# A change to a kernel

A Trainium2 kernel in raw Bass. Each change is traced through the code before it is run; then its result is given, and at the end why.

## The inputs

The reference program's inputs, by name, type and shape:

~~~text
x: float32 [8, 128, 512]
ctx_4096: float32 [8, 128, 512]
mask_1x1xSxS2_bk0: bool [1, 1, 128, 128]
mask_Bx1x4096_ff1: float32 [8, 1, 512]
g_xattn: float32 [2]
g_ffn: float32 [2]
L0_xattn_Wq: float32 [512, 4096]
L0_xattn_Wk: float32 [512, 1024]
L0_xattn_Wv: float32 [512, 1024]
L0_xattn_Wo: float32 [4096, 512]
L0_ffn_W_base: float32 [512, 512]
L0_ffn_b_base: float32 [512]
L0_ffn_lora_A: float32 [16, 8, 512]
L0_ffn_lora_B: float32 [16, 512, 8]
L0_ffn_router_W: float32 [16, 512]
L0_ffn_router_b: float32 [16]
L0_ffn_domain_prior: float32 [16]
L0_ffn_active: int32 [4]
L1_xattn_Wq: float32 [64, 128]
L1_xattn_bq: float32 [64]
L1_xattn_Wk: float32 [64, 128]
L1_xattn_bk: float32 [64]
L1_xattn_Wv: float32 [64, 128]
L1_xattn_bv: float32 [64]
L1_xattn_Wo: float32 [128, 64]
L1_xattn_bo: float32 [128]
L1_ffn_W_gate: float32 [512, 8]
L1_ffn_b_gate: float32 [8]
L1_ffn_W_e: float32 [8, 512, 512]
L1_ffn_b_e: float32 [8, 512]
~~~

## The kernel

This version passes the check below. Parts that the changes do not touch are left out, as marked.

~~~python
from contextlib import ExitStack
import concourse.bass as bass
from concourse import mybir
F32 = mybir.dt.float32
F32R = mybir.dt.float32r
U8 = mybir.dt.uint8
I32 = mybir.dt.int32
U32 = mybir.dt.uint32
ALU = mybir.AluOpType
ACT = mybir.ActivationFunctionType
AX = mybir.AxisListType
P = 128
B = 8
D = 512
KT = D // P
N = B * P
KV = 8
G = 4
# ... lines 19 to 25 left out
E1 = H1 * DH
VA = E1 + H1
PATCH = D // P
EX = 8
# ... lines 30 to 33 left out
VN = PATCH * VA
CREDIT = 4
INV_SQRT_DH = float(1.0 / DH**0.5)
HG = H1 // 2
PARTS = 3 * HG * DH
MASKED = 2818572288.0
def flamingo_gated_two_layers(nc, x, ctx, ctx_t, mask_tq, mask_b, g_xattn, g_ffn, wq0, wk0, wv0, wo0,
# ... lines 41 to 43 left out
    with ExitStack() as stack:
# ... lines 45 to 50 left out
        def sb(name, shape, dt=F32):
            size = 4
            for n in shape[1:]:
                size *= n
            if dt is U8:
                size //= 4
            at = place[0]
            place[0] = at + (size + 31) // 32 * 32
            assert place[0] <= base + ARENA, (name, place[0] - base)
            return nc.alloc_sbuf_tensor_at(name, shape, dt, offset=at)
        def over(name, shape):
            at = place[0]
            raw = sb(name, shape)
            place[0] = at
# ... lines 65 to 69 left out
        xt = nc.alloc_sbuf_tensor_at("xt", [P, KT, N], F32, offset=at_xt)
        at_h = place[0]
        h = sb("h", [P, 2, D])
        ident = sb("ident", [P, P])
# ... lines 74 to 79 left out
        tanh_g = sb("tanh_g", [P, 4])
# ... lines 81 to 88 left out
        denom_inv = sb("denom_inv", [P, 2, G])
        iota = sb("iota", [P, ET])
        active_i = sb("active_i", [P, 4], I32)
        active_f = sb("active_f", [P, 4])
        count = sb("count", [P, 5, ET])
        prior_b = sb("prior_b", [P, ET])
        prior_e = sb("prior_e", [P, ET])
        log_prior = sb("log_prior", [P, ET])
        rb = sb("rb", [P, ET])
        absent = sb("absent", [P, ET])
        absent2 = sb("absent2", [P, ET])
        route_1 = sb("route_1", [P, ET])
        route_bias = sb("route_bias", [P, ET])
        wqk1 = sb("wqk1", [P, P])
        wv1 = sb("wv1", [P, E1])
        wo1 = sb("wo1", [E1 + 1, P])
# ... lines 105 to 111 stand in the diff
        at_1 = place[0]
        ct_hi = sb("ct_hi", [P, KT, N], F32R)
        ct_lo = sb("ct_lo", [P, KT, N], F32R)
        wq_hi = sb("wq_hi", [P, KT, D], F32R)
        wq_raw = over("wq_raw", [P, KT, D])
        wq_lo = sb("wq_lo", [P, KT, D], F32R)
        wk_hi = sb("wk_hi", [P, KT, P], F32R)
        wk_raw = over("wk_raw", [P, KT, P])
        wk_lo = sb("wk_lo", [P, KT, P], F32R)
        wv_hi = sb("wv_hi", [P, KT, 2 * P], F32R)
        wv_raw = over("wv_raw", [P, KT, 2 * P])
        wv_lo = sb("wv_lo", [P, KT, 2 * P], F32R)
        at_2 = place[0]
        wo_raw = sb("wo_raw", [P, G, D])
        wo_hi = sb("wo_hi", [P, G, D], F32R)
        wo_lo = sb("wo_lo", [P, G, D], F32R)
# ... lines 128 to 168 left out
        r_d = sb("r_d", [P, 3, D])
        at_h2 = place[0]
        h2 = sb("h2", [P, 2, D])
        gl = sb("gl", [P, B, EX])
# ... lines 173 to 189 left out
        both = sb("both", [P, B])
# ... lines 191 to 206 left out
        place[0] = at_h2
        gx_lo = sb("gx_lo", [P, 2, KT, P], F32R)
        place[0] = at_xt
        rows_in = sb("rows_in", [P, 3, D])
        hot = sb("hot", [P, B * TOP, P], F32R)
        tile_hot = sb("tile_hot", [P, B * TOP, NC], F32R)
        be_b = sb("be_b", [P, EX, D])
        assert place[0] <= at_xt + 8 * KT * N
        place[0] = at_1 + 24 * KT * D + 7680
        q3 = sb("q3", [P, 2, 2, D], F32R)
        k3 = sb("k3", [P, 2, D], F32R)
        qk_hi = sb("qk_hi", [P, D], F32R)
        keep = sb("keep", [P, 2, D])
        p_w = sb("p_w", [P, 2, D])
        v_pad = sb("v_pad", [P, 2 * H1 * VN + E1 + H1])
# ... lines 222 to 228 stand in the diff
        pen = sb("pen", [B, PATCH, HG, P])
        qk_raw = sb("qk_raw", [P, D])
        qk_lo = sb("qk_lo", [P, D], F32R)
        place[0] = at_1 + 16 * KT * D
        s_max = sb("s_max", [P, 2, 4])
        s_sub = sb("s_sub", [P, 2, D])
        p_t = sb("p_t", [P, 2, D])
        o_inv = sb("o_inv", [P, 2, PATCH * H1])
        o_n = sb("o_n", [P, 2, PATCH * E1])
        assert place[0] <= at_1 + 24 * KT * D
        place[0] = at_xt
        k_blk = sb("k_blk", [P, 2, 2, PATCH, HG, P], F32R)
        assert place[0] <= at_xt + 8 * KT * N
        ps = stack.enter_context(nc.psum_tensor("ps", [P, 8, 512], F32))
        h_rows = nc.dram_tensor("h_rows", (N, D), F32).ap()
# ... lines 244 to 249 left out
        h_ok, ht_mm, hth_ok, htl_ok = sem("h_ok"), sem("ht_mm"), sem("hth_ok"), sem("htl_ok")
# ... lines 251 to 263 left out
        maskb_in, kz_ok, va_ok = sem("maskb_in"), sem("kz_ok"), sem("va_ok")
        hc_ok, keep_ok, pen_ok, pen_raw = sem("hc_ok"), sem("keep_ok"), sem("pen_ok"), sem("pen_raw")
# ... lines 266 to 270 left out
        wo1_ok, ot_mm, ot_ev = sem("wo1_ok"), sem("ot_mm"), sem("ot_ev")
# ... lines 272 to 281 left out
        weh_ok, wel_ok, gate_mm, sel_ok, rank_ok = (sem("weh_ok"), sem("wel_ok"), sem("gate_mm"),
                                                           sem("sel_ok"), sem("rank_ok"))
        y2_mm, td_ok, r_ok, x4_ok, out_done = sem("y2_mm"), sem("td_ok"), sem("r_ok"), sem("x4_ok"), sem("out_done")
        PAD = 2 * H1 * VN + E1 + H1
# ... lines 286 to 290 left out
        def heads(t):
            return t.rearrange("p (a c) -> p a c", a=4)
        def bcast(t, n):
            return t.unsqueeze(1).to_broadcast([t.shape[0], n, t.shape[-1]])
# ... lines 295 to 299 left out
        def _(sp):
# ... lines 301 to 320 left out
            late = [
                (diag[:, :], c_diag), (lower[:, :, :], c_lower),
                (wqk1[:, :], wqk1t), (bqk[:, :], bqk1),
                (wv1[:, :], wv1t), (wo1[0:E1, :], wo1t), (bv1_b[:, :], bv1.unsqueeze(0).to_broadcast([P, E1])),
                (wo1[E1:E1 + 1, :], bo1.unsqueeze(0)), (wg[:, :, :], wgate.rearrange("(k p) e -> p k e", p=P)),
# ... lines 326 to 334 left out
                    sp.wait_ge(vp_mm, CREDIT + 2 * g)
                    load_wv(g // 2)
                sp.wait_ge(wo_lo_ok, CREDIT + G * g)
                load_wo(g)
                sp.wait_ge(qp_mm, CREDIT + 8 * g)
                load_wq(g)
            sp.wait_ge(qp_mm, CREDIT + 8 * KV)
            sp.dma_start(ar_raw[:, :, 0:P], lora_a_t.rearrange("(k p) n -> p k n", p=P)).then_inc(ar_in, 16)
            sp.dma_start(ar_raw[:, :, P:ZR], router_t.rearrange("(k p) n -> p k n", p=P)).then_inc(ar_in, 16)
            sp.dma_start(wb_raw[:, :, :], wbase_t.rearrange("(k p) n -> p k n", p=P)).then_inc(wb_in, 16)
            sp.dma_start(lb[:, :], lora_b).then_inc(lb_in, 16)
            sp.dma_start(bb[:, :], bbase.unsqueeze(0).to_broadcast([P, D])).then_inc(lb_in, 16)
            sp.wait_ge(x1_ok, CREDIT + B * KV)
            def load_ctx(b, j):
                sp.dma_start(ctx_s[:, j, :], ctx[b]).then_inc(ctxs_in[j], 16)
            load_ctx(0, 0)
# ... lines 351 to 357 stand in the diff
            def stack(b):
                j = b % 2
                half = HG * DH
                sp.wait_ge(qkh_ok, CREDIT + b + 1)
                if b >= 1:
                    sp.wait_ge(kb_ok, CREDIT + H1 * b)
                for n, part in ((0, qk_hi), (2, qk_hi), (1, qk_lo)):
                    if n == 1:
                        sp.wait_ge(qkl_ok, CREDIT + b + 1)
                    for g in range(2):
                        rows = slice(E1 + g * half, E1 + (g + 1) * half)
                        sp.dma_start(k3[n * half:(n + 1) * half, g, :].bitcast(F32), part[rows, :].bitcast(F32)).then_inc(k3_in[g], 16)
                if b == 0:
                    sp.wait_ge(pen_ok, CREDIT + 3)
                if b >= 2:
                    sp.wait_ge(s2_mm, CREDIT + H1 * (b - 1))
                for g in range(2):
                    rows = slice(g * half, (g + 1) * half)
                    for n, part in enumerate((qk_hi, qk_hi, qk_lo)):
                        sp.dma_start(q3[n * half:(n + 1) * half, j, g, :].bitcast(F32), part[rows, :].bitcast(F32)).then_inc(q3_in[j], 16)
                    sp.dma_start(k_blk[PARTS:PARTS + 1, j, g, :, :, :].bitcast(F32),
                                 pen[b:b + 1, :, :, :]).then_inc(pen_in[j], 16)
            stack(0)
            stack(1)
# ... lines 382 to 387 stand in the diff
                    load_expert(b - 2)
            sp.wait_ge(ot_mm, CREDIT + B)
            for e in range(FIRST, EX):
                load_expert(e)
            def keep_rows(b):
                sp.wait_ge(h_ok, CREDIT + 2 * B + b + 1)
                sp.dma_start(h_rows[b * P:(b + 1) * P, :], (h if b % 4 < 2 else h2)[:, b % 2, :]).then_inc(hrow_out, 16)
            sp.wait_ge(gelu_ok, CREDIT + B)
            sp.dma_start(route[:, :], c_route[:, P:]).then_inc(route_in, 16)
            sp.dma_start(tri_raw[:, :], c_route[:, 0:P]).then_inc(route_in, 16)
            for b in range(B):
                keep_rows(b)
            sp.wait_ge(gate_mm, CREDIT + B)
            sp.dma_start(be_b[:, :, :], be.unsqueeze(0).to_broadcast([P, EX, D])).then_inc(be_in, 16)
            yv = y_rows[0:TOP * N].rearrange("(k b p) d -> p b k d", k=TOP, b=B)
# ... lines 403 to 423 left out
        def _(gp):
            start_counts(gp, (ones_ok, eps_ok, rstd_ok, wkl_ok, wvl_ok, wql_ok, wo_lo_ok, rope_ok, wbl_ok, x2_ok, kz_ok,
# ... lines 426 to 430 left out
            gp.wait_ge(ones_ok, CREDIT + 3)
            def row_scale(n, b, j):
                gp.wait_ge(aggr_ok, CREDIT + B * n + b + 1)
                nc.gpsimd.tensor_tensor(var_eps[:, j:j + 1], mean_var[:, j, 1:2], ln_eps[:, :], ALU.add).then_inc(eps_ok, 1)
                nc.gpsimd.tensor_copy(mean[:, bass.ds(b, 1)], mean_var[:, j, 0:1])
                gp.wait_ge(eps_ok, CREDIT + B * n + b + 1)
# ... lines 437 to 439 left out
            def wk_split(g):
                gp.wait_ge(wkh_ok, CREDIT + g + 1)
                lo_part(wk_lo[:, :, :], wk_raw[:, :, :], wk_hi[:, :, :], wkl_ok)
            def wv_split(p):
                gp.wait_ge(wvh_ok, CREDIT + p + 1)
                lo_part(wv_lo[:, :, :], wv_raw[:, :, :], wv_hi[:, :, :], wvl_ok)
            def wq_split(g, k):
                gp.wait_ge(wqh_ok, CREDIT + KT * g + k + 1)
                lo_part(wq_lo[:, k, :], wq_raw[:, k, :], wq_hi[:, k, :], wql_ok)
            def wo_split(g, k):
                gp.wait_ge(wo_hi_ok, CREDIT + G * g + k + 1)
                lo_part(wo_lo[:, k, :], wo_raw[:, k, :], wo_hi[:, k, :], wo_lo_ok)
            def rope_sum(g, r):
                gp.wait_ge(rot_ok, CREDIT + 10 * g + r + 1)
                if r < 2:
                    dst = k_t[:, r * HALF:(r + 1) * HALF]
                else:
                    half, head = divmod(r - 2, G)
                    dst = q_t[:, head, half * HALF:(half + 1) * HALF]
                nc.gpsimd.tensor_tensor(dst, rot_a[:, r % 2, :], rot_b[:, r % 2, :], ALU.add).then_inc(rope_ok, 1)
            def group(g, p, odd, last=False):
# ... lines 461 to 464 left out
                if last:
                    for b in range(B):
                        row_scale(1, b, b % 2)
                        gp.wait_ge(wbh_ok, CREDIT + min(b, KT) + 1)
# ... lines 469 to 492 left out
            with gp.Fori(0, PAIRS - 1) as p:
# ... lines 494 to 497 left out
            def ones_columns():
                gp.wait_ge(va_ok, CREDIT + PADS)
                for j in range(2):
                    ones_at = v_pad[:, j * H1 * VN + E1:j * H1 * VN + E1 + H1 * (VN + 1)].rearrange("p (n c) -> p n c", c=VN + 1)
                    nc.gpsimd.memset(ones_at[:, :, 0:VN].rearrange("p n (a w) -> p n a w", w=VA)[:, :, :, 0:1], 1.0).then_inc(va_ok, 1)
            def mixed(b, j):
                gp.wait_ge(tb_ok, CREDIT + b + 1)
                nc.gpsimd.tensor_tensor(X[:, b, :], X[:, b, :], t_b[:, j, :], ALU.add).then_inc(x2_ok, 1)
            def remainder(b):
                gp.wait_ge(qkh_ok, CREDIT + b + 1)
                lo_part(qk_lo[:, :], qk_raw[:, :], qk_hi[:, :], qkl_ok)
            def keys(b, first=0, end=H1):
                for u in range(first, end):
                    patch, g = divmod(u, 2)
                    if u < 2:
                        gp.wait_ge(k3_in[g], 48 * b + 48)
                    if b >= 2:
                        gp.wait_ge(s2_mm, CREDIT + H1 * (b - 2) + u + 1)
                    nc.gpsimd.tensor_tensor(k_blk[0:PARTS, b % 2, g, patch, :, :], bcast(k3[0:PARTS, g, patch * P:(patch + 1) * P].bitcast(F32), HG),
                                            diag[0:PARTS, 0:HG].unsqueeze(2).to_broadcast([PARTS, HG, P]), ALU.mult).then_inc(kb_ok, 1)
            gp.wait_ge(late_in, 16 * N_LATE)
# ... lines 519 to 525 left out
                if b == B - 4:
                    ones_columns()
                    keys(0, 0, KT)
                if b == B - 3:
                    keys(0, KT, H1)
                if b == B - 2:
                    remainder(1)
            row_scale(2, B - 2, 0)
            row_scale(2, B - 1, 1)
            for b in range(1, B):
                keys(b)
                if b + 1 < B:
                    remainder(b + 1)
            def expert_lo(e, k):
                gp.wait_ge(weh_ok, CREDIT + 4 * e + k + 1)
                lo_part(w_lo[:, e, k, :], w_raw[e][:, k, :], w_hi[:, e, k, :], wel_ok)
# ... lines 542 to 547 stand in the diff
                masked(b)
                if b == B - 1:
                    nc.gpsimd.memset(ones_r[:, :].bitcast(F32), 1.0).then_inc(kz_ok, 1)
                row_scale(3, b - 2, b % 2)
            row_scale(3, B - 2, 0)
            row_scale(3, B - 1, 1)
            for n in range(2 * KT, 4 * KT):
                expert_lo(n // KT, n % KT)
            def fetch_rows(i):
                if i >= 3:
                    gp.wait_ge(tr_mm, CREDIT + i - 2)
                nc.gpsimd.indirect_dma_start(rows_in[:, i % 3, :], None, h_rows[:, :],
                                             bass.IndirectOffsetOnAxis(gather_i[:, i:i + 1], 0)).then_inc(rows_ok[i % 3], 16)
            def put_rows(i):
                gp.wait_ge(r_ok, CREDIT + i + 1)
                nc.gpsimd.indirect_dma_start(y_rows[:, :], bass.IndirectOffsetOnAxis(scatter_i[:, i:i + 1], 0),
                                             r_d[:, i % 3, :], None).then_inc(y_out[i % 3], 16)
            gp.wait_ge(hrow_out, 16 * B)
            gp.wait_ge(slot_ok, CREDIT + 19)
            for i in range(3):
                fetch_rows(i)
            gp.wait_ge(slot_ok, CREDIT + 22)
# ... lines 570 to 576 left out
        def _(ac):
            small = [
                (ident[:, :], c_ident), (cos[:, :], c_cos), (sin[:, :], c_sin), (mask8[:, :], mask_tq),
# ... lines 580 to 589 left out
            start_counts(ac, (ot_ev, gates_ok, hth_ok, cth_ok, wkh_ok, wvh_ok, wqh_ok, wo_hi_ok, v_ok, th_ok, ex_ok, ah_ok, wbh_ok,
                              lge_ok, zt_ok, qkh_ok, p_ok, pt_ok, gelu_ok, weh_ok, r_ok, gh_ok))
            def hi_part(dst, raw, done):
                nc.scalar.activation(dst, raw, ACT.Copy).then_inc(done, 1)
# ... lines 594 to 608 left out
            def values(p, t, bank=0):
                ac.wait_ge(vp_mm, CREDIT + 4 * p + t + 1)
                nc.scalar.activation(v_ones[:, 2 * t:2 * t + 2, :, 0:P], ps[:, bank + t % 2, :].rearrange("p (b s n) -> p b s n", b=2, s=2),
                                     ACT.Copy, scale=tanh_g[:, 0:1]).then_inc(v_ok, 1)
            def ctx_split(half):
                ac.wait_ge(ctxt_in[half], 16)
                cols = slice(half * HALF, (half + 1) * HALF)
                for k in range(KT):
                    hi_part(ct_hi[:, k, cols], q_t[:, k, cols], cth_ok)
            def row_hi_first(b):
                ac.wait_ge(ht_mm, CREDIT + b + 1)
                nc.scalar.activation(xt_hi[:, :, b * P:(b + 1) * P], heads(ps[:, 4 + b % 2, :]), ACT.Copy).then_inc(hth_ok, 1)
# ... lines 621 to 626 left out
            nc.scalar.activation(tanh_g[:, :], gates[:, :], ACT.Tanh).then_inc(gates_ok, 1)
# ... lines 628 to 643 left out
            def group(g, p, odd, last=False, first=False):
# ... lines 645 to 649 left out
                def weights(b):
                    bank = ps[:, 2 + b % 2, :]
                    ac.wait_ge(s_mm, CREDIT + B * g + b + 1)
                    nc.scalar.activation(bank, bank, ACT.Tanh, scale=LOGIT_SCALE / CAP).then_inc(th_ok, 1)
                    ac.wait_ge(th_ok, CREDIT + B * g + b + 1)
                    nc.scalar.activation(bank, bank, ACT.Exp, scale=CAP).then_inc(ex_ok, 1)
                weights(0)
                weights(1)
                for b in range(B):
# ... lines 659 to 664 left out
                    nc.scalar.activation(at_hi[:, b % 2, :], ps[:, 6, :], ACT.Copy).then_inc(ah_ok, 1)
# ... lines 666 to 679 left out
            def row_hi(b, j):
# ... lines 681 to 683 left out
                nc.scalar.activation(ht_hi[:, j, :], ps[:, j, :], ACT.Copy).then_inc(hth_ok, 1)
# ... lines 685 to 687 left out
                group(2 * p, p, False)
                group(2 * p + 1, p, True)
            group(KV - 2, PAIRS - 1, False)
            group(KV - 1, PAIRS - 1, True, last=True)
            def round_qk(b):
                ac.wait_ge(qk_ev, CREDIT + b + 1)
                if b >= 1:
                    for g in range(2):
                        ac.wait_ge(k3_in[g], 48 * b)
                    ac.wait_ge(q3_in[1 - b % 2], 48 * (b + b % 2))
                hi_part(qk_hi[:, :], qk_raw[:, :], qkh_ok)
            def zeros(b):
                size = PAD // PADS
                if b == 0:
                    ac.wait_ge(x1_ok, CREDIT + B * KV)
# ... lines 703 to 708 stand in the diff
                ac.wait_ge(lgm_ok, CREDIT + b + 1)
                nc.scalar.activation(lg_e[:, j, :], lg[:, j, :], ACT.Exp, bias=lg_max[:, j:j + 1]).then_inc(lge_ok, 1)
                ac.wait_ge(zt_mm, CREDIT + b + 1)
                nc.scalar.activation(z_wt[:, j, :], ps[:, 6, 0:P], ACT.Copy).then_inc(zt_ok, 1)
            for b in range(B):
                if b == B - 3:
                    round_qk(0)
                if b == B - 1:
                    round_qk(1)
                mix(b, b % 2, b < B - 1)
                zeros(b)
            def turned(b, u):
                ac.wait_ge(pt_mm, CREDIT + 8 * b + u + 1)
                ac.wait_ge(pv2_mm, CREDIT + 8 * b + u - 1)
                nc.scalar.activation(p_t[:, u % 2, :], ps[:, 4 + u % 2, :], ACT.Copy).then_inc(pt_ok, 1)
            def out_turned(b, j):
                ac.wait_ge(ot_mm, CREDIT + b + 1)
                nc.scalar.activation(o_t[0:E1, b, :], ps[0:E1, 6 + j, :], ACT.Copy).then_inc(ot_ev, 1)
            def batch(b, j, first=False, more=True):
                for u in range(H1):
                    ac.wait_ge(sb_ok, CREDIT + 8 * b + u + 1)
                    ac.wait_ge(pt_mm, CREDIT + 8 * b + u - 1)
                    nc.scalar.activation(p_w[:, u % 2, :], s_sub[:, u % 2, :], ACT.Exp, scale=INV_SQRT_DH).then_inc(p_ok, 1)
                    if u >= 1:
                        turned(b, u - 1)
                    elif not first:
                        turned(b - 1, H1 - 1)
                    if u == 4 and not first:
                        out_turned(b - 1, 1 - j)
                    if more and u == 3:
                        round_qk(b + 2)
            batch(0, 0, first=True)
            for b in range(1, B):
                batch(b, b % 2, more=b + 2 < B)
            def expert_hi(e, k):
# ... lines 744 to 752 stand in the diff
                gelu(b)
            ac.wait_ge(ot_mm, CREDIT + B)
            nc.scalar.activation(o_t[0:E1, B - 1, :], ps[0:E1, 7, :], ACT.Gelu).then_inc(gelu_ok, 1)
# ... lines 756 to 761 stand in the diff
            for n in range(4 * KT, EX * KT):
                expert_hi(n // KT, n % KT)
            def rows_hi(i):
                ac.wait_ge(tr_mm, CREDIT + i + 1)
                ac.wait_ge(y2_mm, CREDIT + i - 1)
                nc.scalar.activation(gx_hi[:, i % 2, :, :], heads(ps[:, i % 2, :]), ACT.Copy).then_inc(gh_ok, 1)
            def relu(i):
                ac.wait_ge(td_ok, CREDIT + i + 1)
                if i >= 3:
                    ac.wait_ge(y_out[i % 3], 16 * (i // 3))
                nc.scalar.activation(r_d[:, i % 3, :], ps[:, 4 + i % 4, :], ACT.Relu, scale=1.0 / TOP).then_inc(r_ok, 1)
            rows_hi(0)
            for i in range(NT):
                if i + 1 < NT:
                    rows_hi(i + 1)
                relu(i)
        @block.vector
        def _(ve):
            start_counts(ve, (wo1_ok, ctl_ok, prep_v, cap_ok, stat_ok, aggr_ok, h_ok, htl_ok, rot_ok, e_ok, rec_ok, at_ok, al_ok,
# ... lines 781 to 789 left out
            def normalise(b, j, done, rows=h):
                nc.vector.tensor_scalar(rows[:, j, :], X[:, b, :], mean[:, bass.ds(b, 1)], rstd[:, bass.ds(b, 1)],
                                        ALU.subtract, ALU.mult).then_inc(done, 1)
            def ctx_lo(half):
                cols = slice(half * HALF, (half + 1) * HALF)
                for k in range(KT):
                    ve.wait_ge(cth_ok, CREDIT + KT * half + k + 1)
# ... lines 797 to 820 left out
            nc.vector.tensor_scalar(absent[:, :], count[:, 4, :], 0.5, BIG, ALU.is_gt, ALU.mult).then_inc(prep_v, 1)
            def rotate(g, r):
# ... lines 823 to 828 left out
                nc.vector.tensor_tensor(heads(rot_a[:, r % 2, :]), heads(bank), bcast(cos[:, :], 4), ALU.mult)
                nc.vector.tensor_tensor(heads(rot_b[0:64, r % 2, :]), heads(bank[64:128, :]), bcast(sin[64:128, :], 4), ALU.mult)
                nc.vector.tensor_tensor(heads(rot_b[64:128, r % 2, :]), heads(bank[0:64, :]), bcast(sin[0:64, :], 4),
                                        ALU.mult).then_inc(rot_ok, 1)
            def turned(n, b, bank):
                ve.wait_ge(hth_ok, CREDIT + B * n + b + 1)
                nc.vector.tensor_tensor(xt_lo[:, :, b * P:(b + 1) * P], heads(ps[:, bank, :]),
# ... lines 836 to 865 left out
            nc.vector.tensor_scalar(cap[:, :], ps[:, 7, 0:P], 0.5, TINY, ALU.is_lt, ALU.mult).then_inc(prep_v, 1)
            ve.wait_ge(prep_v, CREDIT + step + 5)
            nc.vector.scalar_tensor_tensor(cap[:, :], maskf[:, :], BIG, cap[:, :], ALU.mult, ALU.add).then_inc(cap_ok, 1)
# ... lines 869 to 876 left out
            def mixed(b, j):
                ve.wait_ge(y_mm, CREDIT + b + 1)
                ve.wait_ge(x2_ok, CREDIT + b - 1)
                nc.vector.scalar_tensor_tensor(t_b[:, j, :], ps[:, 4 + j, :], tanh_g[:, 2:3], bbg[:, :], ALU.mult, ALU.add).then_inc(tb_ok, 1)
            def mix(b, j, first=False, last=False):
# ... lines 882 to 888 left out
                nc.vector.tensor_tensor_reduce(out=lg_n[:, j, :], in0=lg_e[:, j, :], in1=count[:, 4, :], scale=1.0, scalar=0.0,
                                               op0=ALU.mult, op1=ALU.add, accum_out=lg_sum[:, j:j + 1]).then_inc(lgs_ok, 1)
# ... lines 891 to 893 left out
                nc.vector.tensor_scalar(alpha[:, j, :], lg_n[:, j, :], lg_inv[:, j:j + 1], 2.0, ALU.mult, ALU.mult).then_inc(al2_ok, 1)
                ve.wait_ge(al2_ok, CREDIT + b + 1)
                nc.vector.tensor_tensor(z_w[:, j, :].rearrange("p (e r) -> p e r", e=ET),
                                        ps[:, 2 + j, 0:P].rearrange("p (e r) -> p e r", e=ET),
                                        alpha[:, j, :].unsqueeze(2).to_broadcast([P, ET, RANK]), ALU.mult).then_inc(zw_ok, 1)
# ... lines 899 to 902 left out
            def group(g, last=False):
                def mask(b):
                    ve.wait_ge(ex_ok, CREDIT + B * g + b + 1)
                    ve.wait_ge(pv_mm, CREDIT + B * g + b - 1)
                    nc.vector.tensor_tensor(heads(e_w[:, b % 2, :]), heads(ps[:, 2 + b % 2, :]), bcast(cap[:, :], G),
                                            ALU.min).then_inc(e_ok, 1)
                def scale(b):
# ... lines 910 to 915 left out
                    nc.vector.tensor_tensor(attn[:, b % 2, :].rearrange("p (a c n) -> p a c n", a=2, c=2), o[:, :, :, 0:P],
                                            inv.unsqueeze(3).to_broadcast([P, 2, 2, P]), ALU.mult).then_inc(at_ok, 1)
# ... lines 918 to 932 left out
                scale(0)
# ... lines 934 to 936 left out
                for b in range(1, B):
                    scale(b)
# ... lines 939 to 957 left out
            nc.vector.tensor_scalar(bbg[:, :], bb[:, :], tanh_g[:, 2:3], None, ALU.mult).then_inc(bbg_ok, 1)
# ... lines 959 to 965 left out
            def evict(b, j, bank=0):
# ... lines 967 to 969 left out
                nc.vector.scalar_tensor_tensor(qk_raw[:, :], ps[:, bank, :], bqk[:, 0:1], keep[:, j, :], ALU.add, ALU.mult).then_inc(qk_ev, 1)
            def values(b, j):
                ve.wait_ge(vc_mm, CREDIT + b + 1)
                blocks = v_pad[:, j * H1 * VN:j * H1 * VN + H1 * (VN + DH)].rearrange("p (n c) -> p n c", c=VN + DH)
                nc.vector.tensor_tensor(blocks[:, :, 0:VN].rearrange("p n (a w) -> p n a w", w=VA)[:, :, :, 0:DH],
                                        ps[:, 1, 0:PATCH * E1].rearrange("p (a h d) -> p h a d", a=PATCH, h=H1),
                                        bv1_b[:, :].rearrange("p (h d) -> p h d", h=H1).unsqueeze(2).to_broadcast([P, H1, PATCH, DH]),
                                        ALU.add).then_inc(cv_ok, 1)
            def row_max(b, u):
                ve.wait_ge(s2_mm, CREDIT + 8 * b + u + 1)
                nc.vector.tensor_reduce(s_max[:, u % 2, :], heads(ps[:, 2 + u % 2, :]), AX.X, ALU.max).then_inc(mx_ok, 1)
            def less_max(b, u):
                ve.wait_ge(mx_ok, CREDIT + 8 * b + u + 1)
                ve.wait_ge(p_ok, CREDIT + 8 * b + u - 1)
                nc.vector.tensor_tensor(heads(s_sub[:, u % 2, :]), heads(ps[:, 2 + u % 2, :]),
                                        s_max[:, u % 2, :].unsqueeze(2).to_broadcast([P, 4, P]), ALU.subtract).then_inc(sb_ok, 1)
            def over_sums(b, j):
                o = ps[:, 6 + j, 0:VN].rearrange("p (a w) -> p a w", w=VA)
                ve.wait_ge(pv2_mm, CREDIT + 8 * b + 8)
                nc.vector.reciprocal(o_inv[:, j, :].rearrange("p (a h) -> p a h", a=PATCH), o[:, :, E1:VA]).then_inc(oi_ok, 1)
                ve.wait_ge(oi_ok, CREDIT + b + 1)
                nc.vector.tensor_tensor(o_n[:, j, :].rearrange("p (a h d) -> p a h d", a=PATCH, h=H1),
                                        o[:, :, 0:E1].rearrange("p a (h d) -> p a h d", h=H1),
                                        o_inv[:, j, :].rearrange("p (a h) -> p a h", a=PATCH).unsqueeze(3).to_broadcast([P, PATCH, H1, DH]),
                                        ALU.mult).then_inc(on_ok, 1)
# ... lines 995 to 999 left out
                        if first is None or not first:
                            ve.wait_ge(qk_mm, CREDIT + b + 1)
                        rows(b + 2, j, h)
                    if u == 1 and more:
                        kept(b + 2, j)
                    if first and u in (1, 2):
                        row_stats(2, B - 3 + u, (B - 3 + u) % 2, x2_ok)
                    if u == 2 and not first:
                        over_sums(b - 1, 1 - j)
                    if u == 3 and more:
                        evict(b + 2, j)
                    if u == 6 and not last:
                        values(b + 1, 1 - j)
            mix(1, 1)
            for b in range(2, B):
# ... lines 1015 to 1021 stand in the diff
                    ve.wait_ge(pen_ok, CREDIT + 2)
# ... lines 1023 to 1029 stand in the diff
                    evict(0, 0, 7)
                    rows(1, 1, p_w)
                    kept(1, 1)
                if b == B - 3:
                    evict(1, 1, 7)
            mixed(B - 1, 1)
            ve.wait_ge(va_ok, CREDIT + PADS + 2)
            values(0, 0)
            batch(0, 0, first=True)
            for b in range(1, B):
                batch(b, b % 2, more=b + 2 < B, last=b == B - 1)
            over_sums(B - 1, 1)
            def attended(b, j):
                ve.wait_ge(c2_mm, CREDIT + b + 1)
                nc.vector.tensor_tensor(X[:, b, :], ps[:, 2 + j, :], X[:, b, :], ALU.add).then_inc(x3_ok, 1)
                row_stats(3, b, j, x3_ok)
# ... lines 1046 to 1049 left out
                    ve.wait_ge(hrow_out, 16 * 4)
                normalise(b, j, h_ok, h if b % 4 < 2 else h2)
            def expert_lo(n):
                ve.wait_ge(weh_ok, CREDIT + n + 1)
                e, k = divmod(n, KT)
                nc.vector.tensor_tensor(w_lo[:, e, k, :], w_raw[e][:, k, :], w_hi[:, e, k, :].bitcast(F32), ALU.subtract).then_inc(wel_v, 1)
            attended(0, 0)
            attended(1, 1)
            for b in range(2, B):
                attended(b, b % 2)
                final_rows(b - 2, b % 2)
            final_rows(B - 2, 0)
            final_rows(B - 1, 1)
            ve.wait_ge(route_in, 32)
            nc.vector.tensor_copy(tri[:, :], tri_raw[:, :]).then_inc(tri_ok, 1)
            def choose(half):
# ... lines 1066 to 1072 stand in the diff
                mine = gl[:, at, :].unsqueeze(3).to_broadcast([P, 4, EX, EX])
                nc.vector.tensor_tensor(rank_b[:, at, :, :], other, mine, ALU.is_equal).then_inc(rank_ok, 1)
                nc.vector.tensor_tensor(rank_a[:, at, :, :], other, mine, ALU.is_gt).then_inc(rank_ok, 1)
                ve.wait_ge(rank_ok, done + 2)
                nc.vector.tensor_tensor(rank_b[:, at, :, :], rank_b[:, at, :, :], lower[:, :, :].unsqueeze(1).to_broadcast([P, 4, EX, EX]),
                                        ALU.mult).then_inc(rank_ok, 1)
                ve.wait_ge(rank_ok, done + 4)
                nc.vector.tensor_tensor(rank_a[:, at, :, :], rank_a[:, at, :, :], rank_b[:, at, :, :], ALU.add).then_inc(rank_ok, 1)
                ve.wait_ge(rank_ok, done + 5)
                nc.vector.tensor_reduce(rank[:, at, :], rank_a[:, at, :, :], AX.X, ALU.add).then_inc(rank_ok, 1)
                ve.wait_ge(rank_ok, done + 6)
                nc.vector.tensor_scalar(sel[:, at, :], rank[:, at, :], TOP - 0.5, None, ALU.is_lt).then_inc(sel_ok, 1)
            choose(0)
            choose(1)
            ve.wait_ge(rank_mm, CREDIT + 1)
            nc.vector.tensor_reduce(n_e[:, :], ps[:, 0, 0:64].rearrange("p (b e) -> p e b", b=B), AX.X, ALU.add).then_inc(slot_ok, 1)
# ... lines 1089 to 1096 left out
            nc.vector.tensor_tensor(earlier, lower[:, :, :], t_e[:, :].unsqueeze(1).to_broadcast([P, EX, EX]), ALU.mult).then_inc(slot_ok, 1)
# ... lines 1098 to 1101 left out
            nc.vector.scalar_tensor_tensor(slot[:, :, :], bcast(t_before[:, :], B), float(P),
                                           ps[:, 2, 0:64].rearrange("p (b e) -> p b e", b=B), ALU.mult, ALU.add).then_inc(slot_ok, 1)
            ve.wait_ge(slot_ok, CREDIT + 6)
            nc.vector.tensor_tensor(slot[:, :, :], slot[:, :, :], sel[:, :, :].bitcast(F32), ALU.mult).then_inc(slot_ok, 1)
# ... lines 1106 to 1112 left out
            reached = r_d[:, 2, 0:B * TOP * (NC + 1)].rearrange("p (n r) -> p n r", n=B * TOP)
            nc.vector.tensor_tensor(reached, slot2[:, :].unsqueeze(2).to_broadcast([P, B * TOP, NC + 1]), bcast(bounds, B * TOP),
# ... lines 1115 to 1118 left out
            nc.vector.scalar_tensor_tensor(slot_lo[:, :], above[:, :], -float(P), slot2[:, :], ALU.mult, ALU.add).then_inc(slot_ok, 1)
            nc.vector.tensor_tensor(reached[:, :, 0:NC], reached[:, :, 0:NC], reached[:, :, 1:NC + 1], ALU.subtract).then_inc(slot_ok, 1)
            ve.wait_ge(slot_ok, CREDIT + 14)
            nc.vector.tensor_tensor(tile_hot[:, :, :], reached[:, :, 0:NC], entry.unsqueeze(2).to_broadcast([P, B * TOP, NC]),
                                    ALU.mult).then_inc(hot_ok, 1)
            for n in range(KT):
                at = slice(n * KT, (n + 1) * KT)
                nc.vector.tensor_tensor(hot[:, at, :], bcast(iota_lo, KT), slot_lo[:, at].unsqueeze(2).to_broadcast([P, KT, P]),
                                        ALU.is_equal).then_inc(hot_ok, 1)
            ve.wait_ge(list_mm, CREDIT + 1)
            nc.vector.tensor_scalar(second[:, :], ps[:, 3, 128:128 + NC], N + 0.5, -float(N), ALU.is_gt, ALU.mult).then_inc(slot_ok, 1)
# ... lines 1130 to 1135 left out
            nc.vector.tensor_tensor(padding[:, :], padding[:, :], spare, ALU.mult).then_inc(slot_ok, 1)
# ... lines 1137 to 1141 left out
            nc.vector.tensor_tensor(passed, bcast(t_upto[:, :], NC), tile_no.unsqueeze(2).to_broadcast([P, NC, EX]), ALU.is_le).then_inc(slot_ok, 1)
# ... lines 1143 to 1146 left out
            for n in range(TOP):
                nc.vector.tensor_scalar(real[:, n, :], tile_no, t_upto[:, EX - TOP + n:EX - TOP + n + 1], 16.0, ALU.is_lt, ALU.mult).then_inc(real_ok, 1)
# ... lines 1149 to 1154 left out
            def rows_lo(i):
                ve.wait_ge(gh_ok, CREDIT + i + 1)
                nc.vector.tensor_tensor(gx_lo[:, i % 2, :, :], heads(ps[:, i % 2, :]), gx_hi[:, i % 2, :, :].bitcast(F32),
# ... lines 1158 to 1176 left out
            for b in range(B):
                ve.wait_ge(yl_ok[b // 4], 32)
                nc.vector.scalar_tensor_tensor(X[:, b, :], y_in[:, b, 0, :], tanh_g[:, 3:4], X[:, b, :], ALU.mult, ALU.add).then_inc(y0_ok, 1)
            for b in range(B):
                ve.wait_ge(y_ok[b // 2], 32)
                ve.wait_ge(y0_ok, CREDIT + b + 1)
                nc.vector.scalar_tensor_tensor(X[:, b, :], y_in[:, b, 1, :], tanh_g[:, 3:4], X[:, b, :], ALU.mult, ALU.add).then_inc(x4_ok, 1)
        @block.tensor
        def _(pe):
            start_counts(pe, (ot_mm, prep_mm, ht_mm, kp_mm, vp_mm, qp_mm, yb_mm, s_mm, pv_mm, at_mm, wo_mm, z_mm, zt_mm, y_mm, qk_mm, vc_mm, s2_mm,
                              pt_mm, pv2_mm, c2_mm, gate_mm, rank_mm, list_mm, tr_mm, y2_mm))
# ... lines 1188 to 1194 left out
            def turn_rows(n, b, j, bank, rows=h):
                pe.wait_ge(h_ok, CREDIT + B * n + b + 1)
                pe.wait_ge(htl_ok, CREDIT + B * n + b - 1)
                for k in range(KT):
                    last = nc.tensor.transpose(ps[:, bank, k * P:(k + 1) * P], rows[:, j, k * P:(k + 1) * P], ident[:, :])
                last.then_inc(ht_mm, 1)
            def key_tile(g, half, first=0, end=KT):
                if half == 0 and first == 0:
                    pe.wait_ge(wkl_ok, CREDIT + g + 1)
                cols = slice(half * HALF, (half + 1) * HALF)
                last = product(ps[:, half, :], [(wk_hi[:, k, :], wk_lo[:, k, :], ct_hi[:, k, cols], ct_lo[:, k, cols])
# ... lines 1206 to 1222 left out
            def first_keys(half):
                for k in range(KT):
                    pe.wait_ge(ctl_ok, CREDIT + KT * half + k + 1)
                    key_tile(0, half, k, k + 1)
# ... lines 1227 to 1261 left out
            def group(g, p, odd, last=False, first=False):
                def query_tile(q):
                    half, head = divmod(q, G)
                    cols, rows = slice(half * HALF, (half + 1) * HALF), slice(head * P, (head + 1) * P)
                    if q == 0:
                        pe.wait_ge(wql_ok, CREDIT + KT * (g + 1))
                    if first and head == 0:
                        pe.wait_ge(htl_ok, CREDIT + 4 * half + 4)
# ... lines 1270 to 1277 left out
                def next_keys(half, first=0, end=KT):
                    if not last:
                        if first == 0:
                            pe.wait_ge(rot_ok, CREDIT + 10 * g + 9 + half)
                        key_tile(g + 1, half, first, end)
# ... lines 1283 to 1288 left out
                def weighted(b):
                    pe.wait_ge(e_ok, CREDIT + B * g + b + 1)
                    pe.wait_ge(at_ok, CREDIT + B * g + b)
                    for n in range(G):
                        at = (n % 2) * (P + 1)
                        last = nc.tensor.matmul(ps[:, 4 + n // 2, at:at + P + 1], e_w[:, b % 2, n * P:(n + 1) * P],
                                                v_ones[:, b, 1 if odd else 0, 0:P + 1], start=True, stop=True)
                    last.then_inc(pv_mm, 1)
                def turn(b):
                    pe.wait_ge(at_ok, CREDIT + B * g + b + 1)
                    pe.wait_ge(al_ok, CREDIT + B * g + b)
                    for n in range(G):
                        last = nc.tensor.transpose(ps[:, 6, n * P:(n + 1) * P], attn[:, b % 2, n * P:(n + 1) * P], ident[:, :])
# ... lines 1302 to 1351 left out
            def lora(b, j):
                pe.wait_ge(zw_ok, CREDIT + b + 1)
                pe.wait_ge(zt_ok, CREDIT + b)
                nc.tensor.transpose(ps[:, 6, 0:P], z_w[:, j, :], ident[:, :]).then_inc(zt_mm, 1)
# ... lines 1356 to 1375 left out
            def context(b, j):
                pe.wait_ge(cv_ok, CREDIT + b)
                pe.wait_ge(ctxs_in[j], 8 * (b - j) + 16)
                for a in range(PATCH):
                    last = nc.tensor.matmul(ps[:, 1, a * E1:(a + 1) * E1], ctx_s[:, j, a * P:(a + 1) * P], wv1[:, :], start=True, stop=True)
                last.then_inc(vc_mm, 1)
            def scores(b, j, u):
                pe.wait_ge(kb_ok, CREDIT + H1 * b + u + 1)
                if u == 0:
                    pe.wait_ge(q3_in[j], 48 * (b - j) + 96)
                    pe.wait_ge(pen_in[j], 16 * (b - j) + 32)
                pe.wait_ge(sb_ok, CREDIT + 8 * b + u - 1)
                nc.tensor.matmul(ps[:, 2 + u % 2, :], q3[0:PARTS + 1, j, u % 2, (u // 2) * P:(u // 2 + 1) * P],
                                 k_blk[0:PARTS + 1, j, u % 2, u // 2, :, :], start=True, stop=True).then_inc(s2_mm, 1)
            def turn(b, u):
                pe.wait_ge(p_ok, CREDIT + 8 * b + u + 1)
                pe.wait_ge(pt_ok, CREDIT + 8 * b + u - 1)
                for n in range(4):
                    last = nc.tensor.transpose(ps[:, 4 + u % 2, n * P:(n + 1) * P], p_w[:, u % 2, n * P:(n + 1) * P], ident[:, :])
                last.then_inc(pt_mm, 1)
            def weighted(b, j, u):
# ... lines 1397 to 1403 stand in the diff
                    at = j * H1 * VN + head * VN + patch * VA
                    last = nc.tensor.matmul(ps[:, 6 + j, patch * VA:(patch + 1) * VA], p_t[:, u % 2, n * P:(n + 1) * P], v_pad[:, at:at + VA],
                                            start=head == 0, stop=head == H1 - 1)
                last.then_inc(pv2_mm, 1)
            def turn_out(b, j):
                pe.wait_ge(on_ok, CREDIT + b + 1)
                for a in range(PATCH):
                    last = nc.tensor.matmul(ps[0:E1, 6 + j, a * P:(a + 1) * P], o_n[:, j, a * E1:(a + 1) * E1], ident[:, :],
                                            start=True, stop=True)
                last.then_inc(ot_mm, 1)
            def batch(b, j, first=False, more=True, last=False):
                for u in range(H1):
                    if u + 2 < H1:
                        scores(b, j, u + 2)
                    elif not last:
# ... lines 1419 to 1440 left out
            turn(B - 1, H1 - 1)
            weighted(B - 1, 1, H1 - 2)
            weighted(B - 1, 1, H1 - 1)
            turn_out(B - 1, 1)
            def output(b, j):
                pe.wait_ge(om_ok, CREDIT + b + 1)
                pe.wait_ge(x3_ok, CREDIT + b - 1)
                nc.tensor.matmul(ps[:, 2 + j, :], wo1g[:, :], o_t[:, b, :], start=True, stop=True).then_inc(c2_mm, 1)
            def turn_last(b):
                rows = h if b % 4 < 2 else h2
                pe.wait_ge(h_ok, CREDIT + 2 * B + b + 1)
                pe.wait_ge(hth_ok, CREDIT + 2 * B + b - 1)
                for k in range(KT):
                    last = nc.tensor.transpose(ps[:, b % 2, k * P:(k + 1) * P], rows[:, b % 2, k * P:(k + 1) * P], ident[:, :])
                last.then_inc(ht_mm, 1)
# ... lines 1456 to 1465 stand in the diff
                if b < B:
                    output(b, b % 2)
# ... lines 1468 to 1474 stand in the diff
            nc.tensor.matmul(ps[:, 0, 0:64], ones_r[:, :], sel[:, :, :], start=True, stop=True).then_inc(rank_mm, 1)
            nc.tensor.matmul(ps[:, 2, 0:64], tri[:, :], sel[:, :, :], start=True, stop=False)
            for b in range(1, B):
                last = nc.tensor.matmul(ps[:, 2, b * EX:64], ones_r[:, :], sel[:, 0:B - b, :], start=False, stop=b == B - 1)
            last.then_inc(rank_mm, 1)
            for n in range(B * TOP):
                if n % KT == 0:
                    pe.wait_ge(hot_ok, CREDIT + n // KT + 2)
                last = nc.tensor.matmul(ps[:, 3, 128:128 + NC], hot[:, n, :], tile_hot[:, n, :], start=n == 0, stop=n == B * TOP - 1)
            last.then_inc(list_mm, 1)
            def turn_in(i):
                pe.wait_ge(rows_ok[i % 3], 16 * (i // 3) + 16)
                pe.wait_ge(glo_ok, CREDIT + i - 1)
                for k in range(KT):
                    last = nc.tensor.transpose(ps[:, i % 2, k * P:(k + 1) * P], rows_in[:, i % 3, k * P:(k + 1) * P], ident[:, :])
# ... lines 1490 to 1513 left out
def _constants():
# ... lines 1515 to 1522 left out
    diag[:, HG] = row < E1
# ... lines 1524 to 1528 left out
        np.broadcast_to(np.arange(NC), (P, NC))], axis=1).astype(np.float32)
    return {
        "route": route, "ident": np.eye(P, dtype=np.float32), "cos": np.cos(phase).astype(np.float32), "sin": sin.astype(np.float32),
        "diag": diag, "iota": np.broadcast_to(np.arange(ET, dtype=np.float32), (P, ET)), "lower": lower,
    }
def kernel(x, ctx_4096, mask_1x1xSxS2_bk0, mask_Bx1x4096_ff1, g_xattn, g_ffn, L0_xattn_Wq, L0_xattn_Wk, L0_xattn_Wv,
# ... lines 1535 to 1541 left out
    arrays = [
        ("x", x), ("ctx", ctx_4096), ("ctx_t", np.asarray(ctx_4096).reshape(N, D).T),
        ("mask_tq", np.asarray(mask_1x1xSxS2_bk0)[0, 0].T), ("mask_b", mask_Bx1x4096_ff1),
# ... lines 1545 to 1554 left out
        ("c_ident", c["ident"]), ("c_cos", c["cos"]), ("c_sin", c["sin"]), ("c_diag", c["diag"]), ("c_iota", c["iota"]),
# ... lines 1556 to 1566 left out
~~~

## The check

Each version is built for the chip and then run in the instruction-level simulator with its race detector on. The run must end, and the outputs must be finite and agree with the reference within bounds. A version can fail by a data race, a semaphore race, a deadlock, NaN or inf, wrong values, a read of memory that it has not written, or a refusal by the build. The simulator fills memory that was never written with NaN and refuses most reads of bytes that still belong to an earlier tile. The race detector takes semaphore waits and drains, with what follows from them, as order. Queue order serves between TensorE's matmuls and transposes, except in the row-tile case below; on another engine it does not order a compute instruction's write after an earlier compute instruction's read, whatever the distance. It also counts as data races, when nothing orders them, two engines on one PSUM bank and 32-partition quadrant, reads included; two matmuls from different row tiles of one tiling mode into one bank and quadrant; and two Pool instructions in which different Q7 cores both read or both write the same 16 partitions, the cores being counted from each operand's start partition. A wait on an engine's compute instruction covers its earlier compute instructions. Most reads of SBUF or PSUM bytes last written under another tensor's name are refused, padding included.

## Change 1, to the kernel above

~~~diff
--- before.py
+++ after.py
@@ -105,7 +105,7 @@
         bqk = sb("bqk", [P, 1])
         bv1_b = sb("bv1_b", [P, E1])
         diag = sb("diag", [P, HG + 1])
-        wo1g = sb("wo1g", [E1 + 1, P])
+        wo1g = sb("wo1g", [P, P])
         wg = sb("wg", [P, KT, EX])
         bg = sb("bg", [P, EX])
         lower = sb("lower", [P, EX, EX])
@@ -222,7 +222,7 @@
         at_late = place[0] = max(place[0], at_w_hi + 16 * KT * D)
         mask_bb = sb("mask_bb", [P, B, D])
         mask_8 = over("mask_8", [B, D])
-        o_t = sb("o_t", [E1 + 1, B, D])
+        o_t = sb("o_t", [P, B, D])
         ctx_s = sb("ctx_s", [P, 2, D])
         assert place[0] <= at_h2
         place[0] = at_h2
@@ -351,7 +351,6 @@
             load_ctx(1, 1)
             for b in range(B):
                 sp.dma_start(mask_bb[:, b, :], mask_b[b, 0:1, :].to_broadcast([P, D])).then_inc(maskb_in, 16)
-            sp.dma_start(o_t[E1:E1 + 1, :, :], mask_b.rearrange("b o d -> o b d")).then_inc(maskb_in, 16)
             sp.dma_start(mask_8[:, :], mask_b.rearrange("b o d -> (b o) d")).then_inc(pen_raw, 16)
             def load_expert(e):
                 sp.dma_start(w_raw[e][:, :, :], we[e].rearrange("(k p) n -> p k n", p=P)).then_inc(we_in[e], 16)
@@ -382,6 +381,9 @@
             sp.wait_ge(x2_ok, CREDIT + B)
             for b in range(2, B):
                 sp.wait_ge(vc_mm, CREDIT + b - 1)
+                if b == 2:
+                    sp.wait_ge(ot_ev, CREDIT + B)
+                    sp.dma_start(o_t[E1:E1 + 1, :, :], mask_b.rearrange("b o d -> o b d")).then_inc(pen_raw, 16)
                 load_ctx(b, b % 2)
                 stack(b)
                 if b - 2 < FIRST:
@@ -542,6 +544,7 @@
             def masked(b):
                 gp.wait_ge(gelu_ok, CREDIT + b + 1)
                 nc.gpsimd.tensor_tensor(o_t[0:E1, b, :], o_t[0:E1, b, :], mask_bb[0:E1, b, :], ALU.mult).then_inc(om_ok, 1)
+            gp.wait_ge(pen_raw, 32)
             masked(0)
             masked(1)
             for b in range(2, B):
@@ -703,6 +706,7 @@
                 for n in range(2 * b, min(2 * b + 2, PADS)):
                     part = v_pad[:, n * size:(n + 1) * size].rearrange("p (c n) -> p c n", n=size // 5)
                     nc.scalar.activation(part, bcast(ident[:, 0:size // 5], 5), ACT.Copy, scale=0.0).then_inc(va_ok, 1)
+                nc.scalar.activation(heads(o_t[E1:P, b, :]), bcast(ident[E1:P, :], 4), ACT.Copy, scale=0.0).then_inc(ot_ev, 1)
             def mix(b, j, more):
                 if more and b >= 1:
                     row_hi(b + 1, 1 - j)
@@ -744,9 +748,13 @@
                 if k == 0:
                     ac.wait_ge(we_in[e], 16)
                 hi_part(w_hi[:, e, k, :], w_raw[e][:, k, :], weh_ok)
+            def gate_row(b):
+                ac.wait_ge(ot_mm, CREDIT + B + b + 1)
+                nc.scalar.activation(r_d[0:EX, b // 4, b % 4 * P:(b % 4 + 1) * P], ps[0:EX, 4 + b // 4, b % 4 * P:(b % 4 + 1) * P],
+                                     ACT.Copy).then_inc(ot_ev, 1)
             def gelu(b):
                 nc.scalar.activation(o_t[0:E1, b, :], o_t[0:E1, b, :], ACT.Gelu).then_inc(gelu_ok, 1)
-            ac.wait_ge(ot_ev, CREDIT + B - 1)
+            ac.wait_ge(ot_ev, CREDIT + 2 * B - 1)
             gelu(0)
             turned(B - 1, H1 - 1)
             for b in range(1, B - 1):
@@ -756,6 +764,10 @@
             for b in range(B):
                 ac.wait_ge(ht_mm, CREDIT + 2 * B + b + 1)
                 nc.scalar.activation(xt[:, :, b * P:(b + 1) * P], heads(ps[:, b % 2, :]), ACT.Copy).then_inc(hth_ok, 1)
+                if b >= 1:
+                    gate_row(b - 1)
+                if b == B - 1:
+                    gate_row(b)
                 for n in range(2 * b, 2 * b + 2):
                     expert_hi(n // KT, n % KT)
             ac.wait_ge(c2_mm, CREDIT + B)
@@ -1015,7 +1027,9 @@
                 mix(b, b % 2, last=b == B - 1)
                 row_stats(2, b - 2, b % 2, x2_ok)
                 if b == 3:
-                    nc.vector.tensor_scalar(wo1g[:, :], wo1[:, :], tanh_g[0:E1 + 1, 1:2], None, ALU.mult).then_inc(wo1_ok, 1)
+                    nc.vector.memset(wo1g[E1:P, :], 0.0).then_inc(wo1_ok, 1)
+                    ve.wait_ge(wo1_ok, CREDIT + 1)
+                    nc.vector.tensor_scalar(wo1g[0:E1 + 1, :], wo1[:, :], tanh_g[0:E1 + 1, 1:2], None, ALU.mult).then_inc(wo1_ok, 1)
                     nc.vector.memset(q3[PARTS:PARTS + 1, :, :, :].bitcast(F32), 1.0).then_inc(pen_ok, 1)
                     ve.wait_ge(pen_raw, 16)
                     nc.vector.tensor_scalar(mask_8[:, :], mask_8[:, :], 0.0, MASKED, ALU.is_gt, ALU.mult).then_inc(pen_ok, 1)
@@ -1023,7 +1037,7 @@
                     nc.vector.tensor_scalar(pen[:, :, :, :], mask_8[:, :].rearrange("b (a k) -> b a k", a=PATCH).unsqueeze(2).to_broadcast([B, PATCH, HG, P]),
                                             -MASKED, None, ALU.add).then_inc(pen_ok, 1)
                 if b == B - 5:
-                    ve.wait_ge(maskb_in, 16 * (B + 1))
+                    ve.wait_ge(maskb_in, 16 * B)
                     rows(0, 0, p_w)
                     kept(0, 0)
                 if b == B - 4:
@@ -1066,7 +1080,7 @@
                 at = slice(4 * half, 4 * half + 4)
                 done = CREDIT + 6 * half
                 ve.wait_ge(gate_mm, CREDIT + 4 * half + 4)
-                nc.vector.tensor_tensor(gl[:, at, :], ps[:, 4 + half, 0:4 * EX].rearrange("p (b e) -> p b e", b=4),
+                nc.vector.tensor_tensor(gl[:, at, :], ps[:, 6 + half, 0:4 * EX].rearrange("p (b e) -> p b e", b=4),
                                         bcast(bg[:, :], 4), ALU.add).then_inc(rank_ok, 1)
                 ve.wait_ge(rank_ok, done + 1)
                 other = gl[:, at, :].unsqueeze(2).to_broadcast([P, 4, EX, EX])
@@ -1397,7 +1411,7 @@
                 patch, grp = divmod(u, 2)
                 if u == 0:
                     pe.wait_ge(cv_ok, CREDIT + b + 1)
-                    pe.wait_ge(ot_ev, CREDIT + b - 1)
+                    pe.wait_ge(ot_ev, CREDIT + B + b - 1)
                 pe.wait_ge(pt_ok, CREDIT + 8 * b + u + 1)
                 for n in range(4):
                     head = 4 * grp + n
@@ -1456,10 +1470,14 @@
             def gate(b):
                 pe.wait_ge(hth_ok, CREDIT + 2 * B + b + 1)
                 for k in range(KT):
-                    last = nc.tensor.matmul(ps[:, 4 + b // 4, b % 4 * EX:(b % 4 + 1) * EX], xt[:, k, b * P:(b + 1) * P], wg[:, k, :],
+                    last = nc.tensor.matmul(ps[0:EX, 4 + b // 4, b % 4 * P:(b % 4 + 1) * P], wg[:, k, :], xt[:, k, b * P:(b + 1) * P],
                                             start=k == 0, stop=k == KT - 1)
-                last.then_inc(gate_mm, 1)
-            pe.wait_ge(wo1_ok, CREDIT + 1)
+                last.then_inc(ot_mm, 1)
+            def gate_columns(b):
+                pe.wait_ge(ot_ev, CREDIT + 2 * B + b)
+                nc.tensor.transpose(ps[:, 6 + b // 4, b % 4 * EX:(b % 4 + 1) * EX], r_d[0:EX, b // 4, b % 4 * P:(b % 4 + 1) * P],
+                                    ident[0:EX, 0:EX]).then_inc(gate_mm, 1)
+            pe.wait_ge(wo1_ok, CREDIT + 2)
             for b in range(3):
                 output(b, b % 2)
             for b in range(3, B + 3):
@@ -1468,7 +1486,11 @@
                 turn_last(b - 3)
                 if b >= 4:
                     gate(b - 4)
+                if b >= 5:
+                    gate_columns(b - 5)
             gate(B - 1)
+            gate_columns(B - 2)
+            gate_columns(B - 1)
             pe.wait_ge(kz_ok, CREDIT + 1)
             pe.wait_ge(tri_ok, CREDIT + 1)
             pe.wait_ge(sel_ok, CREDIT + 2)
~~~

### Trace

Step 1. Hunks in order.
- `wo1g` and `o_t` grow to P partitions. Per-partition size comes from `shape[1:]`, so no bytes move.
- SP: the `o_t[E1]` mask DMA leaves `maskb_in`. It is issued at b == 2 on `pen_raw`, after a wait for `ot_ev` CREDIT+8.
- Pool: waits `pen_raw` 32 before `masked(0)`.
- ACT: `zeros(b)` also zeroes `o_t[E1:P, b]`, with `ot_ev` +1.
- ACT: `gate_row(b)` is new. It waits `ot_mm` CREDIT+9+b, reads `ps[0:EX, 4 + b // 4]`, writes `r_d` and increments `ot_ev`. The gelu wait becomes CREDIT+15. The calls sit after the `xt` copies.
- DVE: memset of `wo1g[E1:P]`, a wait, then the scale; `maskb_in` wait 16*B; `choose` reads bank 6 + half.
- PE: the `weighted` wait shifts by B. `gate` now writes [8,128] to banks 4/5 on `ot_mm`. `gate_columns` transposes into banks 6/7 on `gate_mm`. The `wo1_ok` wait becomes CREDIT+2.

Step 2. `wo1g`. The sizes (3·4·DH+1 partitions, `qk_hi` rows to 2·E1 = 128) give E1 = 64. The memset covers partitions 64..127 and gives `wo1_ok` +1. DVE waits for that, then writes rows 0..64 for +2. Row 64 is written twice, ordered by `ve.wait_ge(wo1_ok, CREDIT + 1)`. PE waits for +2, so it sees both.

Step 3. `o_t` rows 64..127. `zeros(0)` first waits `x1_ok` CREDIT+B*KV, the same point after which SP used to write row 64 of these bytes. `mask_8` lies at the same offset but on partitions 0..7, so the zeroing does not touch it. The row 64 DMA follows `ot_ev` CREDIT+8, which is all eight zeroings. PE reads `o_t[:, b, :]` after `om_ok`; Pool had waited `pen_raw` 32 and `gelu_ok`, and the latter covers ACT's earlier zeroing. Every byte is written and ordered.

Step 4. Can SP's new wait block for ever? SP already waited `x2_ok` CREDIT+8, which needs ACT's `mix(7)`. After `mix(7)` comes `zeros(7)`, and for b = 7 the added activation has no wait of its own. Of SP's stacks, ACT's `round_qk(1)` needs only `stack(0)`, already issued. It does not block.

Step 5. `pen_raw` has two DMAs. Can the second feed DVE's wait for 16? The second is issued after `x2_ok` CREDIT+8. That needs DVE's `mixed(7)`, which comes after DVE's wait at b = 3. Not a semaphore race. Pool's 32 needs both DMAs in full.

Step 6. `ot_ev` counts. Zeroings: +8. `out_turned(0..6)`: +15. The gelu wait of CREDIT+15 matches. `gate_row(b)` brings it to CREDIT+16+b, and `gate_columns(b)` waits exactly CREDIT+2B+b. `weighted(b)` at u = 0 needs `out_turned(b-2)`, which is the increment reaching 8+(b-1); for b = 2 that is CREDIT+9, for b = 7 CREDIT+14. Matches.
`ot_mm`: `turn_out` brings +8 and `gate(b)` gives +9+b. SP's and ACT's waits for CREDIT+B still mean the eight `turn_out`s.
`maskb_in` now gets 8 DMAs, 128 in total, and the printed wait asks 16*B = 128.

Step 7. Operands of the new gate. `wg[:, k, :]` is [128,8] stationary and `xt[:, k, ...]` is [128,128] moving. The output is [8,128] fp32 in 512 bytes of one bank. The transpose takes [8,128] with an 8×8 identity and gives [128,8]. Shapes agree, and fp32 writes to PSUM are legal. Accumulation groups of one bank follow each other, so clearing has-written bits harms nothing already finished.

Step 8. Who touches bank 4, quadrant 0, during the gate phase? PE's `gate(0..3)` writes columns (b%4)·128 on partitions 0..7, and ACT's `gate_row(0..3)` reads them. Different columns still mean one bank and one quadrant. The Trainium skill's PSUM page states that two engines on one bank and quadrant at once collide even on disjoint columns, and that guarding must be per bank and quadrant. So `gate(1)` must be ordered against `gate_row(0)`.

Run ACT:
- b = 0: `xt` copy 0, `hth_ok` CREDIT+17.
- b = 1: `xt` copy 1, `hth_ok` CREDIT+18; then `gate_row(0)`, which waits `ot_mm` CREDIT+9 and reads bank 4, columns 0:128.

Run PE:
- b = 4: `output(4)`, `turn_last(1)`, `gate(0)`, giving `ot_mm` CREDIT+9.
- b = 5: `output(5)`, `turn_last(2)` (waits `h_ok` CREDIT+19 and `hth_ok` CREDIT+17), then `gate(1)` with `pe.wait_ge(hth_ok, CREDIT + 2 * B + b + 1)` = CREDIT+18. It writes bank 4, columns 128:256. Only then comes `gate_columns(0)`, waiting `ot_ev` CREDIT+16.

The wait that proves `gate_row(0)` done stands after `gate(1)`. The value CREDIT+18 comes from `xt` copy 1, which ACT issues before `gate_row(0)`. In the other direction `gate_row(0)` waits only for `gate(0)`.

Step 9. Could another path close it? `output(5)` waits `om_ok` CREDIT+6 and `x3_ok` CREDIT+4. Pool's `masked(5)` depends on `gelu_ok`, and all gelus precede the ACT loop. `x3_ok` comes from DVE after `c2_mm`, with nothing from `gate_row`. `turn_last(2)` depends on `h_ok` for row block 2; a few lines of `final_rows` are left out, yet the printed increment that marks `gate_row(0)` is `ot_ev`, and the next ACT signals are `weh_ok` and the later `hth_ok`. The printed waits give no reason for normalising block 2 to depend on those. `gate_columns(0)` is too late. The pair is open.

Step 10. Middle and last trips. `gate(2)` waits `hth_ok` CREDIT+19 while `gate_row(1)` follows copy 2: open again in bank 4. `gate(4)` goes to bank 5 while `gate_row(3)` reads bank 4: harmless. `gate(5)` against `gate_row(4)`, and likewise up to `gate(7)` against `gate_row(6)`, are open in bank 5.

Step 11. Banks 6/7. `choose(0)` reads bank 6 after `gate_mm` CREDIT+4, and later transposes go to bank 7, so these are apart. ACT's last Gelu of `ps[0:E1, 7]` precedes the loop and `om_ok` orders it. The placement of `r_d` is in left out lines and stays undecided.

Step 12. Counts, liveness, initialisation and layout hold. The unordered pair PE `gate(b)` write against ACT `gate_row(b-1)` read, in one bank and quadrant, appears six times. Both are released by events close together, so overlap is likely as well as unordered. The forecast is a PSUM bank conflict, reported as a data race.

Verdict before the run: it fails with a data race (chance of passing: 7 in 100).

### Result

The version failed with a data race.

~~~text
PsumBankConflict: PSUM bank conflict (core 0): PE WRITE(ps) and the earlier Activation READ(ps) both use PSUM bank 4, partitions 0-31, and nothing orders them: the earlier instruction is Activation instruction #514 and engine PE is only synchronized with Activation instructions through #513.
Prior Instruction I-2542 : ACT Activation wait:S[ot_mm]>=13 out=[dt.float32@r_d_148_set:[[1536, 8], [1, 128]]] in=[dt.float32@ps_set+2048:[[4096, 8], [1, 128]], 0, 1, 0] func=ActivationFunctionType.Copy  update:S[ot_ev]++1
Current Instruction I-8692 :  PE Matmult wait:S[hth_ok]>=22 out=[dt.float32@ps_set+2176:[[4096, 8], [1, 128]]] in=[dt.float32@xt_52_set+128:[[4096, 128], [1, 128]], dt.float32@wg_90_set:[[32, 128], [1, 8]]] start_tensor_calc=True stop_tensor_calc=False tile_size=(128, 32) tile_position=(0, 0) 
~~~

## Trying a fix

Steps 8 to 10 found it. The prior read waiting `ot_mm` 13 is `gate_row(0)`; the write waiting `hth_ok` 22 is `gate(1)`, both in bank 4. Each `gate(b)` must wait for `gate_row(b - 1)`, whose `ot_ev` is CREDIT+2B+b-1; inside `gate`, one line serves all six pairs.

~~~diff
--- before.py
+++ after.py
@@ -1470,4 +1470,5 @@
             def gate(b):
                 pe.wait_ge(hth_ok, CREDIT + 2 * B + b + 1)
+                pe.wait_ge(ot_ev, CREDIT + 2 * B + b - 1)
                 for k in range(KT):
                     last = nc.tensor.matmul(ps[0:EX, 4 + b // 4, b % 4 * P:(b % 4 + 1) * P], wg[:, k, :], xt[:, k, b * P:(b + 1) * P],
~~~

The new wait puts each `gate_row(b - 1)` read before the `gate(b)` write. No cycle arises: `gate_row(b - 1)` needs `gate(b - 1)` and `xt` copy b, and PE issued that gate and `turn_last(b)` one trip earlier. At b = 0 the count CREDIT+15 comes from `out_turned(6)`, long before. What remains is a fault hidden behind this one: the later columns of `r_d`, whose neighbours stand in left-out lines, or banks 6 and 7. That risk looks modest. Chance of passing: 86 in 100.

The patched version passed the check.

The run confirms that one wait in `gate` closes all six pairs for the check; the patched version was not run on a chip. It cures the fault and keeps the whole change. "Each `gate(b)` must wait for `gate_row(b - 1)`" is too wide: `gate(0)` has no such read, and `gate(4)` writes bank 5 while `gate_row(3)` reads bank 4, so that overlap is given up needlessly. The feared `r_d` and bank 6 and 7 faults did not show.

## Why change 1 failed

The deciding rule is in the check and the Trainium skill's PSUM page: two engines conflict per bank and 32-partition quadrant, whatever the columns. That page reports `PSUM_COLLISION` and wrong data for a TensorE write overlapping a ScalarE read, so a run on a chip could go wrong whenever the two overlap (not run).

In the first kernel `gate` used these banks too, but DVE's `choose` read each bank's gate results only after `ve.wait_ge(gate_mm, CREDIT + 4 * half + 4)`, when all four gates of that bank were done.

The trace in hindsight. The forecast was right. Step 8 decided it, and step 9's search for another path held: the detector found PE synchronized only through the ACT instruction before the read. The count of six in step 12 recounts correctly: `gate(b)` for b = 1, 2, 3, 5, 6, 7; the run names only the first. Step 9 touched left-out lines of `final_rows`, and step 11 left the place of `r_d` open; the patched version writes the same `r_d` bytes and passes, which settles it for the check.

To carry over. When a ScalarE or VectorE access is put between TensorE writes that pack several results into one PSUM bank, check that waits, direct or through other engines, order it before or after each of those writes in the same bank and quadrant, even where the columns are disjoint.
